# Column index row for the one-hot compare of the plain edge stage kept in PSUM instead of SBUF

A Trainium2 kernel in raw Bass, reviewed for correctness before it was run.

## The reference

~~~python
import numpy as np
import jax
import jax.numpy as jnp
def _softmax(x, axis=-1):
    return jax.nn.softmax(x, axis=axis)
def _gelu(x):
    return jax.nn.gelu(x, approximate=True)
def _silu(x):
    return jax.nn.silu(x)
def _sigmoid(x):
    return jax.nn.sigmoid(x)
def _layernorm(x, axis=-1, eps=1e-05):
    m = jnp.mean(x, axis=axis, keepdims=True)
    v = jnp.var(x, axis=axis, keepdims=True)
    return (x - m) / jnp.sqrt(v + eps)
def _scatter_add(tgt, idx, src, axis=0):
    return tgt.at[idx].add(src)
def _segment_sum(src, seg, n):
    return jax.ops.segment_sum(src, seg, n)
kernel_name = 'mk_gnn_preln_d4_gnn_r16_561742'
def setup_inputs(seed: int=0):
    np.random.seed(seed)
    _w = jnp.asarray
    def _rec_inputs():
        import jax
        import jax.numpy as jnp
        _gk = jax.random.key(seed)
        x = -0.0003713 + 1 * jax.random.normal(jax.random.fold_in(_gk, 1), (6250, 256), jnp.float32)
        src = jax.random.randint(jax.random.fold_in(_gk, 2), (100000,), 0, 6250, jnp.int32)
        dst = jax.random.randint(jax.random.fold_in(_gk, 3), (100000,), 0, 6250, jnp.int32)
        _o = jnp.argsort(dst, stable=True)
        src = src[_o]
        dst = dst[_o]
        edge_attr_128 = -5.16925e-05 + 1.00005 * jax.random.normal(jax.random.fold_in(_gk, 11), (100000, 128), jnp.float32)
        edge_attr_32 = -5.25733e-05 + 1.00007 * jax.random.normal(jax.random.fold_in(_gk, 12), (100000, 32), jnp.float32)
        edge_weight = jax.random.uniform(jax.random.fold_in(_gk, 14), (100000,), jnp.float32, 0.0, 0.999998)
        return (x, src, dst, edge_attr_128, edge_attr_32, edge_weight)
    x, src, dst, edge_attr_128, edge_attr_32, edge_weight = _rec_inputs()
    def _L0_gnn_setup():
        import jax, jax.numpy as jnp
        import numpy as np
        N_NODES = 3125
        N_EDGES = 50000
        D_MODEL = 256
        NUM_HEADS = 8
        HEAD_DIM = D_MODEL // NUM_HEADS
        D_FF = 2 * D_MODEL
        NEG_SLOPE = 0.2
        BN_EPS = 1e-05
        def _batch_norm(h, g, b):
            mean = jnp.mean(h, axis=0)
            var = jnp.mean((h - mean) ** 2, axis=0)
            return (h - mean) * jax.lax.rsqrt(var + BN_EPS) * g + b
        key = jax.random.key(seed)
        ks = jax.random.split(key, 16)
        x = jax.random.normal(ks[0], (N_NODES, D_MODEL), dtype=jnp.float32)
        src = jax.random.randint(ks[1], (N_EDGES,), 0, N_NODES)
        off = jax.random.randint(ks[2], (N_EDGES,), 1, N_NODES)
        dst = (src + off) % N_NODES
        edge_index = jnp.stack([src, dst]).astype(jnp.int64)
        def lin(k, fi, fo):
            s = 1.0 / np.sqrt(fi)
            return jax.random.uniform(k, (fi, fo), jnp.float32, -s, s)
        inp = {'x': x, 'edge_index': edge_index, 'Wq': lin(ks[3], D_MODEL, D_MODEL), 'bq': jnp.zeros((D_MODEL,), jnp.float32), 'Wk': lin(ks[4], D_MODEL, D_MODEL), 'bk': jnp.zeros((D_MODEL,), jnp.float32), 'Wv': lin(ks[5], D_MODEL, D_MODEL), 'bv': jnp.zeros((D_MODEL,), jnp.float32), 'Wo': lin(ks[6], D_MODEL, D_MODEL), 'bo': jnp.zeros((D_MODEL,), jnp.float32), 'W1': lin(ks[7], D_MODEL, D_FF), 'b1': jnp.zeros((D_FF,), jnp.float32), 'W2': lin(ks[8], D_FF, D_MODEL), 'b2': jnp.zeros((D_MODEL,), jnp.float32), 'bn1_g': jnp.ones((D_MODEL,), jnp.float32), 'bn1_b': jnp.zeros((D_MODEL,), jnp.float32), 'bn2_g': jnp.ones((D_MODEL,), jnp.float32), 'bn2_b': jnp.zeros((D_MODEL,), jnp.float32)}
        return inp
    _L0_gnn_all = _L0_gnn_setup()
    _L0_gnn_in = {k: v for k, v in _L0_gnn_all.items() if k in ('Wq', 'bq', 'Wk', 'bk', 'Wv', 'bv', 'Wo', 'bo', 'W1', 'b1', 'W2', 'b2', 'bn1_g', 'bn1_b', 'bn2_g', 'bn2_b')}
    del _L0_gnn_all
    def _L1_gnn_setup():
        import jax, jax.numpy as jnp
        import numpy as np
        PI = float(np.pi)
        CUTOFF = 5.0
        N_NODES, N_EDGES = (3125, 31250)
        HIDDEN, FILTERS, RADIAL = (256, 128, 32)
        key = jax.random.key(seed)
        ks = jax.random.split(key, 12)
        inv = lambda f: 1.0 / np.sqrt(f)
        return {'x': jax.random.normal(ks[0], (N_NODES, HIDDEN), jnp.float32), 'rbf': jax.random.normal(ks[1], (N_EDGES, RADIAL), jnp.float32), 'dists': jax.random.uniform(ks[2], (N_EDGES,), jnp.float32), 'edge_index': jax.random.randint(ks[3], (2, N_EDGES), 0, N_NODES, jnp.int64), 'W_n2m': jax.random.uniform(ks[4], (FILTERS, HIDDEN), jnp.float32, -inv(HIDDEN), inv(HIDDEN)), 'b_n2m': jnp.zeros((FILTERS,), jnp.float32), 'W_r2m': jax.random.uniform(ks[5], (FILTERS, RADIAL), jnp.float32, -inv(RADIAL), inv(RADIAL)), 'b_r2m': jnp.zeros((FILTERS,), jnp.float32), 'W_lin1': jax.random.uniform(ks[6], (FILTERS, FILTERS), jnp.float32, -inv(FILTERS), inv(FILTERS)), 'W_lin2': jax.random.uniform(ks[7], (FILTERS, FILTERS), jnp.float32, -inv(FILTERS), inv(FILTERS)), 'b_lin2': jnp.zeros((FILTERS,), jnp.float32), 'W_m2n': jax.random.uniform(ks[8], (HIDDEN, FILTERS), jnp.float32, -inv(FILTERS), inv(FILTERS))}
    _L1_gnn_all = _L1_gnn_setup()
    _L1_gnn_in = {k: v for k, v in _L1_gnn_all.items() if k in ('W_n2m', 'b_n2m', 'W_r2m', 'b_r2m', 'W_lin1', 'W_lin2', 'b_lin2', 'W_m2n')}
    del _L1_gnn_all
    def _L2_gnn_setup():
        import jax, jax.numpy as jnp
        import numpy as np
        N_NODES = 3125
        N_EDGES = 50000
        IN_DIM = 256
        OUT_DIM = 256
        HEADS = 1
        EDGE_DIM = 128
        NEG_SLOPE = 0.01
        key = jax.random.key(seed)
        ks = jax.random.split(key, 8)
        x = jax.random.normal(ks[0], (N_NODES, IN_DIM), dtype=jnp.float32)
        edge_index = jax.random.randint(ks[1], (2, N_EDGES), 0, N_NODES, dtype=jnp.int64)
        edge_attr = jax.random.normal(ks[2], (N_EDGES, EDGE_DIM), dtype=jnp.float32)
        hc = HEADS * OUT_DIM
        Wn = jax.random.normal(ks[3], (hc, IN_DIM), dtype=jnp.float32) / np.sqrt(IN_DIM)
        bn = jnp.zeros((hc,), dtype=jnp.float32)
        We = jax.random.normal(ks[4], (hc, EDGE_DIM), dtype=jnp.float32) / np.sqrt(EDGE_DIM)
        be = jnp.zeros((hc,), dtype=jnp.float32)
        attn = jax.random.normal(ks[5], (1, HEADS, OUT_DIM), dtype=jnp.float32) * np.sqrt(2.0 / (HEADS * OUT_DIM + 1))
        return {'x': x, 'edge_index': edge_index, 'edge_attr': edge_attr, 'Wn': Wn, 'bn': bn, 'We': We, 'be': be, 'attn': attn}
    _L2_gnn_all = _L2_gnn_setup()
    _L2_gnn_in = {k: v for k, v in _L2_gnn_all.items() if k in ('Wn', 'bn', 'We', 'be', 'attn')}
    del _L2_gnn_all
    def _L3_gnn_setup():
        import jax, jax.numpy as jnp
        import numpy as np
        N_NODES = 3125
        N_EDGES = 50000
        D_IN = 256
        D_OUT = 256
        key = jax.random.key(seed)
        k1, k2, k3 = jax.random.split(key, 3)
        x = jax.random.normal(k1, (N_NODES, D_IN), dtype=jnp.float32)
        edge_index = jax.random.randint(k2, (2, N_EDGES), 0, N_NODES, dtype=jnp.int64)
        W = jax.random.normal(k3, (D_IN, D_OUT), dtype=jnp.float32) * (1.0 / np.sqrt(D_IN))
        b = jnp.zeros((D_OUT,), dtype=jnp.float32)
        return {'x': x, 'edge_index': edge_index, 'W': W, 'b': b}
    _L3_gnn_all = _L3_gnn_setup()
    _L3_gnn_in = {k: v for k, v in _L3_gnn_all.items() if k in ('W', 'b')}
    del _L3_gnn_all
    return {'x': x, 'src': src, 'dst': dst, 'edge_attr_128': edge_attr_128, 'edge_attr_32': edge_attr_32, 'edge_weight': edge_weight, 'L0_gnn_Wq': _L0_gnn_in['Wq'], 'L0_gnn_bq': _L0_gnn_in['bq'], 'L0_gnn_Wk': _L0_gnn_in['Wk'], 'L0_gnn_bk': _L0_gnn_in['bk'], 'L0_gnn_Wv': _L0_gnn_in['Wv'], 'L0_gnn_bv': _L0_gnn_in['bv'], 'L0_gnn_Wo': _L0_gnn_in['Wo'], 'L0_gnn_bo': _L0_gnn_in['bo'], 'L0_gnn_W1': _L0_gnn_in['W1'], 'L0_gnn_b1': _L0_gnn_in['b1'], 'L0_gnn_W2': _L0_gnn_in['W2'], 'L0_gnn_b2': _L0_gnn_in['b2'], 'L0_gnn_bn1_g': _L0_gnn_in['bn1_g'], 'L0_gnn_bn1_b': _L0_gnn_in['bn1_b'], 'L0_gnn_bn2_g': _L0_gnn_in['bn2_g'], 'L0_gnn_bn2_b': _L0_gnn_in['bn2_b'], 'L1_gnn_W_n2m': _L1_gnn_in['W_n2m'], 'L1_gnn_b_n2m': _L1_gnn_in['b_n2m'], 'L1_gnn_W_r2m': _L1_gnn_in['W_r2m'], 'L1_gnn_b_r2m': _L1_gnn_in['b_r2m'], 'L1_gnn_W_lin1': _L1_gnn_in['W_lin1'], 'L1_gnn_W_lin2': _L1_gnn_in['W_lin2'], 'L1_gnn_b_lin2': _L1_gnn_in['b_lin2'], 'L1_gnn_W_m2n': _L1_gnn_in['W_m2n'], 'L2_gnn_Wn': _L2_gnn_in['Wn'], 'L2_gnn_bn': _L2_gnn_in['bn'], 'L2_gnn_We': _L2_gnn_in['We'], 'L2_gnn_be': _L2_gnn_in['be'], 'L2_gnn_attn': _L2_gnn_in['attn'], 'L3_gnn_W': _L3_gnn_in['W'], 'L3_gnn_b': _L3_gnn_in['b']}
def reference(x, src, dst, edge_attr_128, edge_attr_32, edge_weight, L0_gnn_Wq, L0_gnn_bq, L0_gnn_Wk, L0_gnn_bk, L0_gnn_Wv, L0_gnn_bv, L0_gnn_Wo, L0_gnn_bo, L0_gnn_W1, L0_gnn_b1, L0_gnn_W2, L0_gnn_b2, L0_gnn_bn1_g, L0_gnn_bn1_b, L0_gnn_bn2_g, L0_gnn_bn2_b, L1_gnn_W_n2m, L1_gnn_b_n2m, L1_gnn_W_r2m, L1_gnn_b_r2m, L1_gnn_W_lin1, L1_gnn_W_lin2, L1_gnn_b_lin2, L1_gnn_W_m2n, L2_gnn_Wn, L2_gnn_bn, L2_gnn_We, L2_gnn_be, L2_gnn_attn, L3_gnn_W, L3_gnn_b):
    import jax
    import jax.numpy as jnp
    def _L0_gnn_ref(x, edge_index, Wq, bq, Wk, bk, Wv, bv, Wo, bo, W1, b1, W2, b2, bn1_g, bn1_b, bn2_g, bn2_b):
        import jax, jax.numpy as jnp
        import numpy as np
        N_NODES = 3125
        N_EDGES = 50000
        D_MODEL = 256
        NUM_HEADS = 8
        HEAD_DIM = D_MODEL // NUM_HEADS
        D_FF = 2 * D_MODEL
        NEG_SLOPE = 0.2
        BN_EPS = 1e-05
        def _batch_norm(h, g, b):
            mean = jnp.mean(h, axis=0)
            var = jnp.mean((h - mean) ** 2, axis=0)
            return (h - mean) * jax.lax.rsqrt(var + BN_EPS) * g + b
        N = x.shape[0]
        Qh = (x @ Wq + bq).reshape(N, NUM_HEADS, HEAD_DIM)
        Kh = (x @ Wk + bk).reshape(N, NUM_HEADS, HEAD_DIM)
        Vh = (x @ Wv + bv).reshape(N, NUM_HEADS, HEAD_DIM)
        s = jnp.einsum('nhc,nhc->nh', Qh, Kh) / jnp.sqrt(jnp.float32(HEAD_DIM))
        loops = jnp.arange(N, dtype=edge_index.dtype)
        src = jnp.concatenate([edge_index[0], loops])
        dst = jnp.concatenate([edge_index[1], loops])
        alpha = jax.nn.leaky_relu(s[src] + s[dst], NEG_SLOPE)
        m = jax.ops.segment_max(alpha, dst, num_segments=N)
        e = jnp.exp(alpha - m[dst])
        denom = jax.ops.segment_sum(e, dst, num_segments=N)
        a = e / denom[dst]
        msg = Vh[src] * a[:, :, None]
        attn = jax.ops.segment_sum(msg, dst, num_segments=N).reshape(N, D_MODEL)
        h = attn @ Wo + bo
        h = x + h
        h = _batch_norm(h, bn1_g, bn1_b)
        h2 = jax.nn.relu(h @ W1 + b1) @ W2 + b2
        h = _batch_norm(h + h2, bn2_g, bn2_b)
        return h
    def _L1_gnn_ref(x, rbf, dists, edge_index, W_n2m, b_n2m, W_r2m, b_r2m, W_lin1, W_lin2, b_lin2, W_m2n):
        import jax, jax.numpy as jnp
        import numpy as np
        PI = float(np.pi)
        CUTOFF = 5.0
        N_NODES, N_EDGES = (3125, 31250)
        HIDDEN, FILTERS, RADIAL = (256, 128, 32)
        edge_attr = rbf @ W_r2m.T + b_r2m
        h = x @ W_n2m.T + b_n2m
        C = 0.5 * (jnp.cos(dists * (PI / CUTOFF)) + 1.0)
        W = edge_attr * C[:, None]
        h = h @ W_lin1.T
        msg = h[edge_index[0]] * W
        agg = jax.ops.segment_sum(msg, edge_index[1], num_segments=x.shape[0])
        h = agg @ W_lin2.T + b_lin2
        return h @ W_m2n.T
    def _L2_gnn_ref(x, edge_index, edge_attr, Wn, bn, We, be, attn):
        import jax, jax.numpy as jnp
        import numpy as np
        N_NODES = 3125
        N_EDGES = 50000
        IN_DIM = 256
        OUT_DIM = 256
        HEADS = 1
        EDGE_DIM = 128
        NEG_SLOPE = 0.01
        N = x.shape[0]
        H, C = (attn.shape[1], attn.shape[2])
        src, dst = (edge_index[0], edge_index[1])
        h = x @ Wn.T + bn
        e = edge_attr @ We.T + be
        xj = h[src].reshape(-1, H, C)
        ee = e.reshape(-1, H, C)
        a = jax.nn.leaky_relu(jnp.sum((xj + ee) * attn, axis=-1), NEG_SLOPE)
        m = jax.ops.segment_max(a, dst, num_segments=N)
        a = jnp.exp(a - m[dst])
        denom = jax.ops.segment_sum(a, dst, num_segments=N)
        a = a / (denom[dst] + 1e-16)
        msg = (xj * a[..., None]).reshape(-1, H * C)
        out = jax.ops.segment_sum(msg, dst, num_segments=N)
        return jax.nn.relu(out)
    def _L3_gnn_ref(x, edge_index, W, b):
        import jax, jax.numpy as jnp
        import numpy as np
        N_NODES = 3125
        N_EDGES = 50000
        D_IN = 256
        D_OUT = 256
        N = x.shape[0]
        loops = jnp.arange(N, dtype=edge_index.dtype)
        src = jnp.concatenate([edge_index[0], loops])
        dst = jnp.concatenate([edge_index[1], loops])
        deg = jax.ops.segment_sum(jnp.ones_like(dst, dtype=x.dtype), dst, num_segments=N)
        dinv = jax.lax.rsqrt(deg)
        norm = dinv[src] * dinv[dst]
        xw = jnp.matmul(x, W)
        msg = xw[src] * norm[:, None]
        agg = jax.ops.segment_sum(msg, dst, num_segments=N)
        return jax.nn.relu(agg + b)
    edge_index = jnp.stack([src, dst])
    h = jnp.maximum(_layernorm(x, axis=-1), 0.0)
    x = x + _L0_gnn_ref(h, edge_index, L0_gnn_Wq, L0_gnn_bq, L0_gnn_Wk, L0_gnn_bk, L0_gnn_Wv, L0_gnn_bv, L0_gnn_Wo, L0_gnn_bo, L0_gnn_W1, L0_gnn_b1, L0_gnn_W2, L0_gnn_b2, L0_gnn_bn1_g, L0_gnn_bn1_b, L0_gnn_bn2_g, L0_gnn_bn2_b)
    h = jnp.maximum(_layernorm(x, axis=-1), 0.0)
    x = x + _L1_gnn_ref(h, edge_attr_32, edge_weight, edge_index, L1_gnn_W_n2m, L1_gnn_b_n2m, L1_gnn_W_r2m, L1_gnn_b_r2m, L1_gnn_W_lin1, L1_gnn_W_lin2, L1_gnn_b_lin2, L1_gnn_W_m2n)
    h = jnp.maximum(_layernorm(x, axis=-1), 0.0)
    x = x + _L2_gnn_ref(h, edge_index, edge_attr_128, L2_gnn_Wn, L2_gnn_bn, L2_gnn_We, L2_gnn_be, L2_gnn_attn)
    h = jnp.maximum(_layernorm(x, axis=-1), 0.0)
    x = x + _L3_gnn_ref(h, edge_index, L3_gnn_W, L3_gnn_b)
    return x
_drawn_inputs = setup_inputs
def setup_inputs(seed=0):
    import zlib
    import numpy as np
    out = dict(_drawn_inputs(seed))
    spreads = {'L0_gnn_bq': (0.0, 0.8),
     'L0_gnn_bk': (0.0, 0.8),
     'L0_gnn_bv': (0.0, 2.0),
     'L0_gnn_bo': (0.0, 2.0),
     'L0_gnn_b1': (0.0, 0.538),
     'L0_gnn_b2': (0.0, 2.0),
     'L0_gnn_bn1_g': (1.0, 0.538),
     'L0_gnn_bn1_b': (0.0, 0.8),
     'L0_gnn_bn2_g': (1.0, 0.2),
     'L0_gnn_bn2_b': (0.0, 0.1),
     'L1_gnn_b_n2m': (0.0, 0.302),
     'L1_gnn_b_r2m': (0.0, 0.31),
     'L1_gnn_b_lin2': (0.0, 0.273),
     'L2_gnn_bn': (0.0, 0.1),
     'L2_gnn_be': (0.0, 2.0),
     'L3_gnn_b': (0.0, 0.1)}
    factors = {'edge_weight': 8.0, 'L0_gnn_Wq': 8.0, 'L0_gnn_Wk': 8.0}
    for name, (base, spread) in spreads.items():
        noise = np.random.default_rng([zlib.crc32(name.encode()), seed]).standard_normal(out[name].shape)
        drawn = base * np.exp(spread * noise) if base else spread * noise
        out[name] = jnp.asarray(drawn.astype(out[name].dtype))
    for name, factor in factors.items():
        out[name] = (out[name] * factor).astype(out[name].dtype)
    return out
~~~

## The kernel before

This version passed the check below.

Parts that the change does not touch are left out, as marked.

~~~python
from contextlib import ExitStack
import numpy as np
import concourse.bass as bass
from concourse import mybir
F32 = mybir.dt.float32
BF16 = mybir.dt.bfloat16
I32 = mybir.dt.int32
ALU = mybir.AluOpType
ACT = mybir.ActivationFunctionType
AX_X = mybir.AxisListType.X
DVE_ENGINE = mybir.EngineType.DVE
PE_ENGINE = mybir.EngineType.PE
SP_ENGINE = mybir.EngineType.SP
ACT_ENGINE = mybir.EngineType.Activation
POOL_ENGINE = mybir.EngineType.Pool
P = 128
N_NODES, N_EDGES = 6250, 100000
D = 256
HEADS, HEAD_DIM = 8, 32
FF = 512
FILTERS, RADIAL = 128, 32
EDGE_DIM = 128
NB = -(-N_NODES // P)
N_PAD = NB * P
LAST = N_NODES - (NB - 1) * P
TILES = -(-N_EDGES // P)
GROUPS = -(-TILES // P)
E_PAD = GROUPS * P * P
G = 8
RING = 4
BATCHES = -(-(TILES + NB - 1) // G)
TURNS = BATCHES // RING
STEPS = (BATCHES + 4) * G
HALF = STEPS // 2
SLOTS = G * P
NO_NODE = 1 << 24
BIG = 1e30
ROWS_OUT = 4
LN_EPS = BN_EPS = 1e-5
ATT0_SLOPE, ATT2_SLOPE = 0.2, 0.01
CUTOFF = 5.0
ROUNDER = 1.5 * 2.0 ** 23
ROW0 = D + HEADS
ACC_W = D + 2 * HEADS + 1
ROW2 = D + 2
CHUNK = 448
CHUNKS = N_PAD // CHUNK
CONST = {}
_at = 0
for _name, _w in (("iota_k", STEPS), ("iota_n", P), ("ident", P), ("tile", GROUPS), ("p_first", 1), ("p_last", 1)):
    CONST[_name] = (_at, _at + _w)
    _at += _w
CONST_W = _at
COLS = {}
# ... lines 55 to 59 left out
COLS_W = _at
# ... lines 61 to 78 left out
def build(nc, inp, out):
    top = ExitStack()
    with top:
        carriers = nc.alloc_semaphore("carriers")
        held = []
        def sem(name):
            held.append(nc.alloc_semaphore(name))
# ... lines 86 to 90 left out
        def sb(stack, name, shape, dt=F32):
            return stack.enter_context(nc.sbuf_tensor(name, shape, dt))
        def scratch(name, shape, dt=F32):
            return nc.dram_tensor(name, shape, dt, kind="Internal").ap()
# ... lines 95 to 100 left out
        banks = top.enter_context(nc.psum_tensor("banks", [P, 8, 512], F32))
        const = sb(top, "const", [P, CONST_W])
        cols = sb(top, "cols", [P, COLS_W])
        X = sb(top, "X", [P, NB, D])
# ... lines 105 to 126 left out
        ident = const_("ident")
        iota_n = const_("iota_n")
        def node_rows(ap, b):
            return ap[bass.ds(b * P, P), :]
        st = ExitStack()
        with st:
# ... lines 133 to 165 left out
            with nc.Block() as blk:
                at = {}
                @blk.vector
                def _(dve):
# ... lines 170 to 181 left out
                    dve.wait_ge(next_in, 16)
                    v.tensor_scalar(block_i[:, 0, :].unsqueeze(2), dst_i[:, :, 0:1], 7, None, ALU.arith_shift_right)
                    v.tensor_scalar(block_i[:, 1, :].unsqueeze(2), next_i[:, :, :], 7, None, ALU.arith_shift_right)
                    dve.wait_ge(const_in, 32)
                    now = step(v.tensor_copy(dst_f[:, :, :], dst_i[:, :, :]))
# ... lines 187 to 255 left out
                def _(sp):
# ... lines 257 to 266 left out
                    sp.dma_start(key_line[1:1 + GROUPS * P * P].rearrange("(g p e) -> p g e", p=P, e=P), key_row[:, :, :]).then_inc(key_out, 16)
                    sp.dma_start(key_line[0:1].unsqueeze(0), mark[:, :]).then_inc(key_out, 16)
                    sp.wait_ge(key_out, 32)
                    sp.dma_start(key_prev[:, :, :], key_line[0:GROUPS * P * P].rearrange("(g p e) -> p g e", p=P, e=P)).then_inc(key_back, 16)
                    sp.wait_ge(restart_ready, 1)
                    sp.dma_start(restart_line[0:GROUPS * P * P].rearrange("(g p e) -> p g e", p=P, e=P), restart[:, :, :]).then_inc(restart_out, 16)
                    sp.dma_start(restart_line[GROUPS * P * P:].unsqueeze(0), mark_b[:, :]).then_inc(restart_out, 16)
                    sp.wait_ge(restart_out, 32)
                    with nc.allow_non_contiguous_dma(reason="one word of each batch"):
                        sp.dma_start(goes_on_b[:, :].unsqueeze(2), restart_line[0:(BATCHES + 1) * SLOTS].rearrange("(o j e) -> o j e", o=1, e=SLOTS)[:, :, 0:1]).then_inc(goes_on_in, 16)
                    sp.wait_ge(x_in, 16)
                    sp.wait_ge(bias_in, 16)
# ... lines 279 to 321 left out
        VAR_STEP, COEF_STEP = 3, 5
        def node_stage(tag, weights, weight_cols, load_extra, pe_mm, pe_mm2, dve_row, act_mid, pool_extra, table, row_w, row_init, extra_alloc):
            st = ExitStack()
            with st:
# ... lines 326 to 339 left out
                S = dict(w=w, h=h, hT=hT, row=row, extra=extra, product=product, row_ready=row_ready, chain=chain, mid_product=mid_product,
# ... lines 341 to 489 left out
        def keep_own(pool, b, u, S):
            pool.wait_ge(S["row_ready"], ready(b))
            nc.gpsimd.tensor_copy(acc[:, bass.ds(b, 1), 0:D].squeeze(1), S["row"][:, u, :]).then_inc(S["row_taken"], 1)
        def gather_batches(pool, table, width, rows, stage, staged, gathered, summed_tile, ahead):
            def gather(n, u):
                pool.wait_ge(summed_tile, summed(n - RING, G - 1))
                pool.sem_inc(carriers, 1)
                pool.wait_ge(staged, n + 1)
                pool.sem_inc(carriers, 1)
                for q in range(G):
# ... lines 500 to 506 left out
            for u in range(RING):
                pool.wait_ge(gathered[u], 16 * G * (TURNS + (u < ahead)))
        def stage_indices(act, n, u, stage, staged, gathered):
            if later(n, RING - 1):
                act.wait_ge(gathered[u], arrived(n - RING, u))
            nc.scalar.copy(stage[:, u, :], src_idx[:, bass.ds(n * G, G)]).then_inc(staged, 1)
        def arrived(n, u):
            return (n - u) * (16 * G // RING) + 16 * G
# ... lines 515 to 518 left out
        def summed(j, q):
            return (j + RING) * G + q + 1
        def sum_tile(pe, j, q, onehot, rows, summed_tile, added, width):
            pe.wait_ge(added, j * G + q + 1)
            nc.tensor.matmul(banks[:, 2 + q % 4, 0:width], onehot, rows, start=True, stop=True).then_inc(summed_tile, 1)
        def add_tile(dve, j, q, block, summed_tile, added, width):
            dve.wait_ge(summed_tile, summed(j, q))
            dve.wait_ge(added, j * G + q + 4)
            at = acc[:, bass.ds(block, 1), 0:width].squeeze(1)
            nc.vector.tensor_tensor(at, at, banks[:, 2 + q % 4, 0:width], ALU.add).then_inc(added, 1)
        def softmax_edges(tag, table, row_w, sum_w, heads):
            many = heads > 1
            slope = ATT0_SLOPE if many else ATT2_SLOPE
            GH = G * heads
            ring_w = max(row_w, sum_w)
            st = ExitStack()
            with st:
                rows = sb(st, f"{tag}_rows", [P, RING, G, ring_w])
                stage = sb(st, f"{tag}_stage", [P, RING, G], I32)
                hot = sb(st, f"{tag}_hot", [P, RING, G, P])
                apart = sb(st, f"{tag}_apart", [P, G, P])
                restart = sb(st, f"{tag}_restart", [heads, 2, SLOTS + 1], BF16)
# ... lines 541 to 554 left out
                restart_in = [sem(f"{tag}_restart_in{u}") for u in range(2)]
                (staged, apart_ready, hot_ready, val_ready, val_turned, scan_fwd, scan_ready, max_turned, leaky_ready, power_ready, ends_ready, exp_ready,
                 weighted, delta_ready, scale_ready, scaled, summed_tile, added, logit_ready) = (sem(f"{tag}_{n}") for n in (
                     "staged", "apart_ready", "hot_ready", "val_ready", "val_turned", "scan_fwd", "scan_ready", "max_turned", "leaky_ready",
                     "power_ready", "ends_ready", "exp_ready", "weighted", "delta_ready", "scale_ready", "scaled", "summed_tile", "added", "logit_ready"))
                if many:
                    hotT_psum, hotT_ready, dst_scores, sums_ready, own_ready = (sem(f"{tag}_{n}") for n in (
                        "hotT_psum", "hotT_ready", "dst_scores", "sums_ready", "own_ready"))
                scan_psum = banks[0:heads, 0:2, :].rearrange("h b e -> h (b e)")
                DST_AT, MAX_AT = 0, 128
                with nc.Block() as blk:
                    @blk.gpsimd
                    def _(pool):
                        gather_batches(pool, table, row_w, rows, stage, staged, gathered, summed_tile, 2)
                    @blk.sync
                    def _(sp):
# ... lines 571 to 581 left out
                    def _(act):
                        def one_hot(n, u):
                            if later(n):
                                act.wait_ge(hot_ready, n)
                            for q in range(G):
                                last = nc.scalar.activation(apart[:, q, :], iota_n, ACT.Abs, bias=dst_loc[:, bass.ds(n * G + q, 1)], scale=-1.0)
                            last.then_inc(apart_ready, 1)
                            act.wait_ge(apart_ready, n + 1)
                            nc.scalar.activation(hot[:, u, :, :], apart[:, :, :], ACT.Relu, bias=ones[:, 0:1], scale=-1.0).then_inc(hot_ready, 1)
                        def keep_hotT(n):
                            for g in range(G // 4):
# ... lines 593 to 600 left out
                        def exponent(n, u):
# ... lines 602 to 605 left out
                            else:
                                nc.scalar.activation(weight[:, u, :], power[:, 0, :], ACT.Exp).then_inc(exp_ready, 1)
                                act.wait_ge(hot_ready, n + 1)
                                act.wait_ge(exp_ready, n + 1)
                                act.wait_ge(summed_tile, summed(n - 2, G - 1))
                                for q in range(G):
                                    nc.scalar.activation(weighted_hot[:, u % 2, q, :], hot[:, u, q, :], ACT.Copy, scale=weight[:, u, q:q + 1]).then_inc(weighted, 1)
                            if many:
                                act.wait_ge(leaky_ready, n + 2)
# ... lines 615 to 621 left out
                        for n in range(RING):
                            stage_indices(act, n, n, stage, staged, gathered)
                        for n in range(3):
                            one_hot(n, n)
                        act.wait_ge(hot_ready, 3)
                        if many:
                            keep_hotT(0)
# ... lines 629 to 633 left out
                        with edge_turns(nc, ACT_ENGINE) as i:
                            for r in range(RING):
                                j = i * RING + r
                                stage_indices(act, j + RING, r, stage, staged, gathered)
                                if many:
                                    own_logit(j + 1)
# ... lines 640 to 644 left out
                    def _(pe):
                        pe.sem_inc(summed_tile, RING * G)
                        def turn_hot(n, u, g):
                            if g == 0:
                                pe.wait_ge(hot_ready, n + 1)
                                if later(n, 1):
                                    pe.wait_ge(scale_ready, n - 1)
                            if later(n) or g > 0:
                                pe.wait_ge(hotT_ready, n * (G // 4) + g)
                            for q in range(4 * g, 4 * g + 4):
                                last = nc.tensor.transpose(banks[:, 6, (q % 4) * P:(q % 4 + 1) * P], hot[:, u, q, :], ident)
                            last.then_inc(hotT_psum, 1)
                        def dst_side(n):
# ... lines 658 to 678 left out
                        def delta(n, u):
                            pe.wait_ge(hot_ready, n + 1)
                            pe.wait_ge(ends_ready, n + 1)
                            if later(n):
                                pe.wait_ge(scale_ready, n)
                            before, first = hot[:, (u - 1) % RING, G - 1, :], hot[:, u, 0, :]
                            nc.tensor.matmul(banks[:, 6, 0:heads], before, ends[:, u, 1, :], start=True, stop=False)
                            nc.tensor.matmul(banks[:, 6, 0:heads], first, ends[:, u, 0, :], start=False, stop=True).then_inc(delta_ready, 1)
                        def sums_of(j, u, q):
                            if many:
                                if q == 0:
                                    pe.wait_ge(weighted, j + 1)
                                by = hot[:, u, q, :]
                            else:
                                pe.wait_ge(weighted, j * G + q + 1)
                                by = weighted_hot[:, u % 2, q, :]
                            sum_tile(pe, j, q, by, rows[:, u, q, 0:sum_w], summed_tile, added, sum_w)
                        if many:
                            for n in range(2):
# ... lines 698 to 727 left out
                    def _(dve):
                        v = nc.vector
                        dve.sem_inc(scan_ready, 2)
                        dve.sem_inc(added, 4)
                        v.memset(maxes[:, :], 0.0).then_inc(scan_fwd, 1)
                        v.memset(leaky[:, :, :, :], 0.0)
                        v.memset(hot[:, RING - 1, :, :], 0.0)
                        if many:
                            v.memset(rows[:, :, :, ACC_W - 1:ACC_W], 1.0)
# ... lines 737 to 741 left out
                        def value(n, u):
# ... lines 743 to 747 left out
                            else:
                                v.tensor_tensor(sums[:, 0, :].unsqueeze(2), rows[:, u, :, D + 1:D + 2], edge_q[:, bass.ds(n * G, G)].unsqueeze(2), ALU.add).then_inc(logit_ready, 1)
                                dve.wait_ge(logit_ready, n + 1)
                                v.scalar_tensor_tensor(val[:, :], sums[:, 0, :], slope, sums[:, 0, :], ALU.mult, ALU.max).then_inc(val_ready, 1)
# ... lines 752 to 778 left out
                        def powers(n, u):
                            dve.wait_ge(leaky_ready, n + 2)
                            if many:
                                v.tensor_tensor(power[:, :, :], leaky[:, u, 0:2, :], leaky[:, u, 2, :].unsqueeze(1).broadcast_to([P, 2, GH]),
                                                ALU.subtract).then_inc(power_ready, 1)
                                return
                            v.tensor_scalar(ends[:, u, 0, :], leaky[:, u, 2, 0:1], same_first[:, bass.ds(n, 1)], None, ALU.mult)
                            v.tensor_scalar(ends[:, u, 1, :], leaky[:, (u - 1) % RING, 2, GH - 1:GH], same_last[:, bass.ds(n, 1)], None, ALU.mult).then_inc(ends_ready, 1)
                        def weigh(n, u):
                            dve.wait_ge(exp_ready, n + 1)
                            to = rows[:, u, :, 0:D].rearrange("p t (h c) -> p t h c", h=HEADS)
                            e = rows[:, u, :, D:ROW0].unsqueeze(3).broadcast_to([P, G, HEADS, HEAD_DIM])
                            v.tensor_tensor(to, to, e, ALU.mult).then_inc(weighted, 1)
                        def rescale(j, block):
                            dve.wait_ge(scale_ready, j + 1)
                            dve.wait_ge(added, j * G + 4)
                            if many:
                                num = acc[:, bass.ds(block, 1), 0:D].squeeze(1).rearrange("p (h c) -> p h c", h=HEADS)
                                den = acc[:, bass.ds(block, 1), D:D + 2 * HEADS].squeeze(1).rearrange("p (c h) -> p c h", c=2)
                                v.tensor_tensor(num, num, scale_to[:, :].unsqueeze(2).broadcast_to([P, HEADS, HEAD_DIM]), ALU.mult)
                                v.tensor_tensor(den, den, scale_to[:, :].unsqueeze(1).broadcast_to([P, 2, HEADS]), ALU.mult).then_inc(scaled, 1)
                            else:
                                at = acc[:, bass.ds(block, 1), 0:sum_w].squeeze(1)
# ... lines 802 to 809 left out
                        if many:
                            logit(0, 0)
                        take_max(0, 0)
                        if many:
                            leak(0, 0)
                        powers(0, 0)
                        value(1, 1)
                        if many:
                            keep_dst()
                            weigh(0, 0)
                        with edge_turns(nc, DVE_ENGINE) as i:
                            for r in range(RING):
                                j, u, un, w = i * RING + r, r, (r + 1) % RING, (r + 1) % 2
                                blocks = load_blocks(DVE_ENGINE, j)
                                def add(q):
                                    add_tile(dve, j, q, blocks[q], summed_tile, added, sum_w)
                                rescale(j, blocks[0])
                                scan_on(j + 1, w)
                                add(0)
                                scan_back(j + 1, w)
                                add(1)
                                if many:
                                    logit(j + 1, un)
                                add(2)
                                take_max(j + 1, un)
                                add(3)
                                if many:
                                    leak(j + 1, un)
                                add(4)
                                powers(j + 1, un)
                                add(5)
                                value(j + 2, (r + 2) % RING)
                                add(6)
                                if many:
                                    keep_dst()
                                add(7)
                                if many:
                                    weigh(j + 1, un)
        def plain_edges(tag, table, width, filtered):
            st = ExitStack()
            with st:
                rows = sb(st, f"{tag}_rows", [P, RING, G, width])
                stage = sb(st, f"{tag}_stage", [P, RING, G], I32)
                hot = sb(st, f"{tag}_hot", [P, RING, G, P])
                if filtered:
                    scaled = sb(st, f"{tag}_scaled", [P, 2, G, RADIAL + 1])
                    edge_in = sb(st, f"{tag}_edge_in", [P, RING, G, EDGE_DIM + RADIAL])
                    scaledT = sb(st, f"{tag}_scaledT", [3 * (RADIAL + 1), 2, 3, P])
                    wr = sb(st, f"{tag}_wr", [3 * (RADIAL + 1), 3 * FILTERS])
                    we = sb(st, f"{tag}_we", [P, 2 * EDGE_DIM])
                    attn = sb(st, f"{tag}_attn", [P, 2, P])
                    we_attn = sb(st, f"{tag}_we_attn", [P, EDGE_DIM])
                    be_attn = sb(st, f"{tag}_be_attn", [P, 1])
                    logit_part = sb(st, f"{tag}_logit_part", [P, G, EDGE_DIM])
                gathered = [sem(f"{tag}_gathered{u}") for u in range(RING)]
                staged, hot_ready, summed_tile, added = (sem(f"{tag}_{n}") for n in ("staged", "hot_ready", "summed_tile", "added"))
                if filtered:
                    edge_ready = [sem(f"{tag}_edge_in{u}") for u in range(RING)]
                    (scaled_ready, turned, scaledT_ready, filters, filtered_rows, logits, products, w_in, attn_ready,
                     we_attn_psum, we_attn_ready) = (sem(f"{tag}_{n}") for n in (
                         "scaled_ready", "turned", "scaledT_ready", "filters", "filtered_rows", "logits", "products", "w_in",
                         "attn_ready", "we_attn_psum", "we_attn_ready"))
                    by_bank = ((0, 0, 3, 0), (1, 3, 6, 0), (0, 6, 7, 3), (1, 7, 8, 3))
                with nc.Block() as blk:
                    @blk.gpsimd
                    def _(pool):
                        gather_batches(pool, table, width, rows, stage, staged, gathered, summed_tile, 1)
                    if filtered:
                        @blk.sync
                        def _(sp):
                            for to, name in ((wr, "w_r2m"), (we, "we")):
                                sp.dma_start(to[:, :], inp[name]).then_inc(w_in, 16)
                            def load(n, u):
                                tiles = nc.values_load_multi_w_load_instructions(
                                    step_tile[0:1, bass.ds(n * G, G)], engines=[SP_ENGINE], min_val=0, max_val=TILES - 1,
                                    skip_runtime_bounds_check_because="clamped when they were made")[1]
                                sp.wait_ge(scaled_ready, n + 1)
                                sp.sem_inc(carriers, 1)
                                sp.wait_ge(logits, n + 1)
                                sp.sem_inc(carriers, 1)
                                for q in range(G):
                                    sp.dma_start(edge_in[:, u, q, :], inp["edge_attr"][bass.ds(tiles[q] * P, P), :]).then_inc(edge_ready[u], 16)
                            for n in range(2):
                                load(n, n)
                            with edge_turns(nc, SP_ENGINE) as i:
                                for r in range(RING):
                                    load(i * RING + r + 2, (r + 2) % RING)
                            for u in range(RING):
                                sp.wait_ge(edge_ready[u], 16 * G * (TURNS + (u < 2)))
                    @blk.scalar
                    def _(act):
                        if filtered:
                            act.sem_inc(scaledT_ready, 2)
                        def keep_scaledT(n, w):
                            act.wait_ge(turned, ready(n))
                            act.wait_ge(filters, free(n))
                            nc.scalar.copy(scaledT[:, w, :, :], banks[0:3 * (RADIAL + 1), 6 + w, 0:3 * P].rearrange("p (g e) -> p g e", g=3)).then_inc(scaledT_ready, 1)
                        for n in range(RING):
                            stage_indices(act, n, n, stage, staged, gathered)
                        if filtered:
                            keep_scaledT(0, 0)
                            keep_scaledT(1, 1)
                        with edge_turns(nc, ACT_ENGINE) as i:
                            for r in range(RING):
                                stage_indices(act, i * RING + r + RING, r, stage, staged, gathered)
                                if filtered:
                                    keep_scaledT(i * RING + r + 2, r % 2)
                    @blk.tensor
                    def _(pe):
                        pe.sem_inc(summed_tile, RING * G)
                        if filtered:
                            pe.sem_inc(turned, 2)
                            pe.sem_inc(filters, 2)
                            pe.wait_ge(w_in, 32)
                            pe.wait_ge(attn_ready, 1)
                            for c0, c1, rhs in ((0, EDGE_DIM, lambda k: we[:, k * EDGE_DIM:(k + 1) * EDGE_DIM]), (EDGE_DIM, EDGE_DIM + 1, lambda k: col("be", k))):
                                for k in range(2):
                                    last = nc.tensor.matmul(banks[:, 2, c0:c1], attn[:, k, :], rhs(k), start=(k == 0), stop=(k == 1))
                            last.then_inc(we_attn_psum, 1)
                            pe.wait_ge(we_attn_ready, 1)
                        def turn_scaled(n, w):
                            pe.wait_ge(scaled_ready, n + RING + 1)
                            pe.wait_ge(scaledT_ready, free(n))
                            for g, q in enumerate((0, 3, 5)):
                                last = nc.tensor.transpose(banks[0:3 * (RADIAL + 1), 6 + w, g * P:(g + 1) * P],
                                                           scaled[:, w, q:q + 3, :].rearrange("p q c -> p (q c)"), ident)
                            last.then_inc(turned, 1)
                        def make_filters(n, w):
                            pe.wait_ge(scaledT_ready, ready(n))
                            if later(n):
                                pe.wait_ge(filtered_rows, n)
                            for bank, q0, q1, at in by_bank:
                                g, c = min(q0 // 3, 2), (q0 - (0, 3, 5)[min(q0 // 3, 2)])
                                last = nc.tensor.matmul(banks[:, bank, at * P:(at + q1 - q0) * P], scaledT[:, w, g, :],
                                                        wr[:, c * FILTERS:(c + q1 - q0) * FILTERS], start=True, stop=True)
                            last.then_inc(filters, 1)
                        def sums_of(j, u, q):
                            if q == 0:
                                if filtered:
                                    pe.wait_ge(filtered_rows, j + 1)
                                else:
                                    pe.wait_ge(gathered[u], arrived(j, u))
                                pe.wait_ge(hot_ready, j + 1)
                            sum_tile(pe, j, q, hot[:, u, q, :], rows[:, u, q, :], summed_tile, added, width)
                        if filtered:
                            turn_scaled(0, 0)
                            turn_scaled(1, 1)
                            make_filters(0, 0)
                        with edge_turns(nc, PE_ENGINE) as i:
                            for r in range(RING):
                                j, u = i * RING + r, r
                                for q in range(G // 2):
                                    sums_of(j, u, q)
                                if filtered:
                                    make_filters(j + 1, (r + 1) % 2)
                                for q in range(G // 2, G):
                                    sums_of(j, u, q)
                                if filtered:
                                    turn_scaled(j + 2, r % 2)
                    @blk.vector
                    def _(dve):
                        v = nc.vector
                        dve.sem_inc(added, 4)
                        if filtered:
                            dve.sem_inc(logits, RING)
                            dve.sem_inc(scaled_ready, RING)
                            for k in range(2):
                                last = v.tensor_scalar(attn[:, k, :], ones[:, :], col("attn", k), None, ALU.mult)
                            last.then_inc(attn_ready, 1)
                            dve.wait_ge(we_attn_psum, 1)
                            v.tensor_copy(we_attn[:, :], banks[:, 2, 0:EDGE_DIM])
                            v.tensor_copy(be_attn[:, :], banks[:, 2, EDGE_DIM:EDGE_DIM + 1]).then_inc(we_attn_ready, 1)
                            dve.wait_ge(we_attn_ready, 1)
                        def one_hot(n, u):
                            where = dst_loc[:, bass.ds(n * G, G)]
                            v.tensor_tensor(hot[:, u, :, :], iota_n.unsqueeze(1).broadcast_to([P, G, P]),
                                            where.unsqueeze(2).broadcast_to([P, G, P]), ALU.is_equal).then_inc(hot_ready, 1)
                        def scale_radial(n, u, w):
                            dve.wait_ge(edge_ready[u], arrived(n, u))
                            dve.wait_ge(turned, free(n))
                            by = cutoff[:, bass.ds(n * G, G)].unsqueeze(2)
                            v.tensor_copy(scaled[:, w, :, RADIAL:], by)
                            v.tensor_tensor(scaled[:, w, :, 0:RADIAL], edge_in[:, u, :, EDGE_DIM:], by.broadcast_to([P, G, RADIAL]), ALU.mult).then_inc(scaled_ready, 1)
                        def filter_rows(n, u, part):
                            if part == 0:
                                dve.wait_ge(gathered[u], arrived(n, u))
                                dve.wait_ge(filters, ready(n))
                            for bank, q0, q1, at in by_bank[2 * part:2 * part + 2]:
                                to = rows[:, u, q0:q1, :]
                                last = v.tensor_tensor(to, to, banks[:, bank, at * P:(at + q1 - q0) * P].rearrange("p (q f) -> p q f", q=q1 - q0), ALU.mult)
                            if part == 1:
                                last.then_inc(filtered_rows, 1)
                        def logit_products(n, u):
                            dve.wait_ge(edge_ready[u], arrived(n, u))
                            dve.wait_ge(logits, n + RING)
                            v.tensor_tensor(logit_part[:, :, :], edge_in[:, u, :, 0:EDGE_DIM], we_attn[:, :].unsqueeze(1).broadcast_to([P, G, EDGE_DIM]), ALU.mult).then_inc(products, 1)
                        def edge_logits(n):
                            dve.wait_ge(products, n + 1)
                            v.tensor_reduce(edge_q[:, bass.ds(n * G, G)], logit_part[:, :, :], AX_X, ALU.add).then_inc(logits, 1)
                        one_hot(0, 0)
                        if filtered:
                            for n in range(2):
                                scale_radial(n, n, n)
                                logit_products(n, n)
                                edge_logits(n)
                            for part in range(2):
                                filter_rows(0, 0, part)
                        with edge_turns(nc, DVE_ENGINE) as i:
                            for r in range(RING):
                                j, u, un, u2 = i * RING + r, r, (r + 1) % RING, (r + 2) % RING
                                blocks = load_blocks(DVE_ENGINE, j)
                                def add(q):
                                    add_tile(dve, j, q, blocks[q], summed_tile, added, width)
                                if filtered:
                                    logit_products(j + 2, u2)
                                add(0)
                                if filtered:
                                    edge_logits(j + 2)
                                add(1)
                                one_hot(j + 1, un)
                                add(2)
                                if filtered:
                                    filter_rows(j + 1, un, 0)
                                add(3)
                                if filtered:
                                    filter_rows(j + 1, un, 1)
                                add(4)
                                if filtered:
                                    scale_radial(j + 2, u2, r % 2)
                                for q in range(5, G):
                                    add(q)
# ... lines 1041 to 1064 left out
        BN_VAR_STEP = 2
# ... lines 1066 to 1068 left out
        def layer0_tail():
            st = ExitStack()
            with st:
                RT = sb(st, "RT", [P, 2, N_PAD])
# ... lines 1073 to 1078 left out
        def attention_out(RT, part, whole, scaling):
            st = ExitStack()
            with st:
# ... lines 1082 to 1095 left out
                DEG_STEP = 2
                with nc.Block() as blk:
# ... lines 1098 to 1154 left out
                    def _(dve):
# ... lines 1156 to 1167 left out
                        link(v.reciprocal(per_node[:, 0, :], per_node[:, 0, :]))
                        link(v.tensor_tensor(own[:, :, :], acc[:, :, D + HEADS:D + 2 * HEADS], per_node[:, 0, :].unsqueeze(2).broadcast_to([P, NB, HEADS]), ALU.mult))
                        link(v.tensor_tensor(own[:, :, :], own[:, :, :], per_node[:, 1, :].unsqueeze(2).broadcast_to([P, NB, HEADS]), ALU.add))
                        link(v.tensor_tensor(share[:, :, :], acc[:, :, D:ROW0], own[:, :, :], ALU.add))
                        dve.wait_ge(root, 1)
                        v.reciprocal(dinv[:, :], per_node[:, 2, :])
                        link(v.reciprocal(share[:, :, :], share[:, :, :]))
                        def by_head(ap, b):
                            return ap[:, bass.ds(b, 1), :].squeeze(1).unsqueeze(2).broadcast_to([P, HEADS, HEAD_DIM])
                        def split(ap):
                            return ap.rearrange("p (h c) -> p h c", h=HEADS)
# ... lines 1179 to 1198 left out
        def feed_forward(RT, part, whole, scaling):
            st = ExitStack()
            with st:
# ... lines 1202 to 1207 left out
                M = FF // P
# ... lines 1209 to 1407 left out
        def gcn_out():
            st = ExitStack()
            with st:
                part = sb(st, "gc_part", [P, 2, D])
                part_ready, updated, out_done = (sem(f"gc_{n}") for n in ("part_ready", "updated", "out_done"))
                OUT = 4
# ... lines 1414 to 1455 left out
def constants():
# ... lines 1457 to 1460 left out
    part("iota_k")[:] = np.arange(STEPS)
    part("iota_n")[:] = p
    part("ident")[:] = np.eye(P)
    part("tile")[:] = np.arange(GROUPS) * P + p[:, None]
# ... lines 1465 to 1467 left out
def kernel(**inputs):
# ... lines 1469 to 1510 left out
    inp = {n: nc.dram_tensor(f"in_{n}", v.shape, mybir.dt.from_np(v.dtype), kind="ExternalInput").ap() for n, v in arrays.items()}
    out = nc.dram_tensor("out", (N_NODES, D), F32, kind="ExternalOutput").ap()
# ... lines 1513 to 1516 left out
~~~

## The change

The plain edge stage builds its one-hot matrices on VectorE by comparing a row of column numbers with each edge's local destination. The change copies that row once into the 128 columns of PSUM bank 6 that the stage leaves free, and the compare reads it from there. The compare then has only one SBUF input, so it should no longer take the SBUF read interface that VectorE shares with GpSimd, which is generating gather descriptors at the same time.

~~~diff
--- before.py
+++ after.py
@@ -861,9 +861,9 @@
                     we_attn = sb(st, f"{tag}_we_attn", [P, EDGE_DIM])
                     be_attn = sb(st, f"{tag}_be_attn", [P, 1])
                     logit_part = sb(st, f"{tag}_logit_part", [P, G, EDGE_DIM])
                 gathered = [sem(f"{tag}_gathered{u}") for u in range(RING)]
-                staged, hot_ready, summed_tile, added = (sem(f"{tag}_{n}") for n in ("staged", "hot_ready", "summed_tile", "added"))
+                staged, hot_ready, summed_tile, added, columns_ready = (sem(f"{tag}_{n}") for n in ("staged", "hot_ready", "summed_tile", "added", "columns_ready"))
                 if filtered:
                     edge_ready = [sem(f"{tag}_edge_in{u}") for u in range(RING)]
                     (scaled_ready, turned, scaledT_ready, filters, filtered_rows, logits, products, w_in, attn_ready,
                      we_attn_psum, we_attn_ready) = (sem(f"{tag}_{n}") for n in (
@@ -969,8 +969,11 @@
                     @blk.vector
                     def _(dve):
                         v = nc.vector
                         dve.sem_inc(added, 4)
+                        columns = banks[:, 6, 512 - P:512]
+                        v.tensor_copy(columns, iota_n).then_inc(columns_ready, 1)
+                        dve.wait_ge(columns_ready, 1)
                         if filtered:
                             dve.sem_inc(logits, RING)
                             dve.sem_inc(scaled_ready, RING)
                             for k in range(2):
@@ -981,9 +984,9 @@
                             v.tensor_copy(be_attn[:, :], banks[:, 2, EDGE_DIM:EDGE_DIM + 1]).then_inc(we_attn_ready, 1)
                             dve.wait_ge(we_attn_ready, 1)
                         def one_hot(n, u):
                             where = dst_loc[:, bass.ds(n * G, G)]
-                            v.tensor_tensor(hot[:, u, :, :], iota_n.unsqueeze(1).broadcast_to([P, G, P]),
+                            v.tensor_tensor(hot[:, u, :, :], columns.unsqueeze(1).broadcast_to([P, G, P]),
                                             where.unsqueeze(2).broadcast_to([P, G, P]), ALU.is_equal).then_inc(hot_ready, 1)
                         def scale_radial(n, u, w):
                             dve.wait_ge(edge_ready[u], arrived(n, u))
                             dve.wait_ge(turned, free(n))
~~~

## The check

The check is the build for the chip, then a run in the instruction-level simulator with its race detector on. The run must end, and the outputs must be finite and agree with the reference within bounds. The ways it can end:

A. it passes
B. a data race: two accesses to the same memory (SBUF, PSUM or DRAM) that nothing orders, a PSUM bank conflict among them
C. a semaphore race: a wait that different increments can meet, or an increment or clear that is not ordered with a wait and can change what the wait sees
D. deadlock or hang: instructions wait on each other for ever, whether the build finds the cycle, the simulator stops, or the run times out
E. NaN or inf turns up in an output or on the way
F. wrong values: finite, but they differ from the reference by more than the check allows
G. a read of memory that was never written or still holds another tile's data, or an access out of bounds
H. the build refuses the kernel: no space, an operand or instruction that the hardware rules do not allow, or a check of the builder such as low-precision accumulation
I. the chip stops the program with an error

## The review, before the run

**Shapes and values.** `columns = banks[:, 6, 512 - P:512]` is [128, 128] fp32. It is broadcast exactly as `iota_n` was. The compare has one PSUM and one SBUF input, which VectorE allows. The copy is fp32 to fp32, so 0..127 stay exact and numerics do not change.

**Initialisation.** `v.tensor_copy(columns, iota_n).then_inc(columns_ready, 1)` is followed by a wait for 1 on the same engine. There is one increment and one wait per call, outside the loop. The semaphore name carries the tag, so the two calls do not collide. No cyclic wait is added.

**Unfiltered call.** Sums use banks `2 + q % 4`, that is 2 to 5. Nothing else in the block touches bank 6. Safe.

**Filtered call, bytes.** `turn_scaled` writes `banks[0:99, 6 + w, 0:384]`, and `columns` is 384:512, so no byte is overwritten. The transposes clear written-bits over the bank but not data. The old code already relies on this: `by_bank` starts a second matmul at column 384 of bank 0 and then reads columns 0:384.

**Filtered call, PE write against DVE read of bank 6.**
- `one_hot(j+1)` precedes `scale_radial(j+2)` on VectorE. `turn_scaled(j+2)` waits `scaled_ready >= n + RING + 1`, which is j+7. The count starts at 4, so that needs `scale_radial(j+2)`.
- In the other direction, `turn_scaled(j+1)` precedes `sums_of(j, u, 0)` on PE. `add(0)` of trip j waits for that sum, and `one_hot(j+1)` follows `add(1)`.
- In the prologue, `turn_scaled(0, 0)` waits for count 5, which comes after `one_hot(0, 0)`.

All PE/DVE pairs are therefore ordered.

**Filtered call, ACT read against DVE read of bank 6.** This place deserves the least trust. `keep_scaledT(n, w)` on ScalarE reads `banks[0:99, 6 + w, 0:384]`, which is bank 6 for every even n. Its waits are `turned` and `filters`, both from PE.

Take n = 2:
- PE runs `turn_scaled(2, 0)` at the end of trip 0. ScalarE may then start `keep_scaledT(2, 0)`.
- PE goes on to `sums_of(1, 1, 0)` and `sums_of(1, 1, 1)`. They wait on `filtered_rows`, `hot_ready` and `added`, and none of these depends on `keep_scaledT(2, 0)`.
- VectorE in trip 1 does `add(0)`, `edge_logits(3)`, `add(1)`, then `one_hot(2, 2)`, which reads bank 6.
- The first VectorE wait that depends on ScalarE's copy is `dve.wait_ge(filters, ready(n))` in `filter_rows(2, 2, 0)`. It comes after `one_hot(2, 2)`.

So `keep_scaledT(2, 0)` and `one_hot(2, 2)` have no path between them in either direction. They use the same bank and the same quadrants from two engines. The pair recurs for every even batch.

The Trainium skill's "PSUM — Partial Sum Buffer" page says two engines may not access one bank and quadrant at once. It includes a ScalarE read against a VectorE read at disjoint columns; colliding reads mostly return wrong data.

Before the change, in this stage, banks 6 and 7 were read only by ScalarE and banks 0 to 5 only by VectorE. `one_hot` read SBUF, so the missing order was harmless.

In time the two are probably apart. The ScalarE copy is about half a microsecond, and VectorE has a product, a reduction and two adds to run first. That is slack and not an order, so a detector that follows semaphores would report the pair. The doubt is whether it counts two reads of one bank as a conflict. If it requires a write, this version passes.

**Other.** No SBUF is added. Two semaphores are added over the two calls, far from a likely limit. Gather, staging and edge loads are untouched, and `hot_ready` still counts one per batch.

Chances: A 37%, B 55%, C 1%, D 1%, E 1%, F 1%, G 2%, H 1%, I 1%.

Forecast: B.

## The result

The version failed with a data race.

~~~text
PsumBankConflict: PSUM bank conflict (core 0): DVE READ(banks) and the earlier Activation READ(banks) both use PSUM bank 6, partitions 0-31, and nothing orders them: the earlier instruction is Activation instruction #2447 and engine DVE is only synchronized with Activation instructions through #2445. Two engines may not access one 2048-byte PSUM bank within the same 32-partition quadrant at the same time, reads included and whether or not their bytes overlap (here partitions 0-98 on Activation and 0-127 on DVE): the bank is one single-ported RAM per partition and the hardware does not arbitrate. On trn2 the NEFF runs to completion and NRT reports TRAINIUM_NC_ERROR_TYPE_PSUM_COLLISION (NRT_EXEC_COMPLETED_WITH_ERR, code 1004), a colliding read can return corrupted data and a colliding Activation or DVE write is mostly dropped; measured for every pairing of a PE write, an Activation read or write and a DVE read or write in one block, clean across quadrants and across banks. Order the two with a semaphore wait, or put them on different banks. (neuron-cc's scheduler fences such pairs, in a pass concourse does not run; Tile serializes the accesses to each PSUM bank.)
Prior Instruction I-5279 : ACT TensorCopy wait:S[e1_filters]>=R[Activation_tmp_5276] out=[dt.float32@e1_scaledT_set:[[768, 99], [1, 384]]] in=[dt.float32@banks_set+3072:[[4096, 99], [1, 384]]]  update:S[e1_scaledT_ready]++1
Current Instruction I-5847 : DVE TensorTensor out=[dt.float32@e1_hot_set+2048:[[4096, 128], [1, 1024]]] in=[dt.float32@banks_set+3456:[[4096, 128], [0, 8], [1, 128]], dt.float32@dst_loc_set:R[DVE_tmp_5848][[864, 128], [1, 8], [0, 128]]] op=AluOpType.is_equal  update:S[e1_hot_ready]++1
~~~

## The repair

A later version passed the same check. Against the failing version:

~~~diff
--- before.py
+++ after.py
@@ -964,21 +964,22 @@
                                     make_filters(j + 1, (r + 1) % 2)
                                 for q in range(G // 2, G):
                                     sums_of(j, u, q)
                                 if filtered:
                                     turn_scaled(j + 2, r % 2)
                     @blk.vector
                     def _(dve):
                         v = nc.vector
                         dve.sem_inc(added, 4)
-                        columns = banks[:, 6, 512 - P:512]
-                        v.tensor_copy(columns, iota_n).then_inc(columns_ready, 1)
-                        dve.wait_ge(columns_ready, 1)
+                        columns = iota_n if filtered else banks[:, 6, 0:P]
+                        if not filtered:
+                            v.tensor_copy(columns, iota_n).then_inc(columns_ready, 1)
+                            dve.wait_ge(columns_ready, 1)
                         if filtered:
                             dve.sem_inc(logits, RING)
                             dve.sem_inc(scaled_ready, RING)
                             for k in range(2):
                                 last = v.tensor_scalar(attn[:, k, :], ones[:, :], col("attn", k), None, ALU.mult)
                             last.then_inc(attn_ready, 1)
                             dve.wait_ge(we_attn_psum, 1)
                             v.tensor_copy(we_attn[:, :], banks[:, 2, 0:EDGE_DIM])
                             v.tensor_copy(be_attn[:, :], banks[:, 2, EDGE_DIM:EDGE_DIM + 1]).then_inc(we_attn_ready, 1)
~~~

## Why

**The fault.** The change moved an operand of `one_hot` from SBUF into PSUM bank 6: `columns = banks[:, 6, 512 - P:512]`. In the filtered call that bank already has a reader on ScalarE. `keep_scaledT` copies `banks[0:3 * (RADIAL + 1), 6 + w, 0:3 * P]`, which is bank 6 whenever `w` is 0. The bytes are disjoint, columns 0 to 383 against 384 to 511, but the bank and quadrants are shared.

**The tool's numbers.** The ScalarE input is `banks_set+3072`, and 3072 = 6 × 512, so bank 6 column 0. It covers 99 partitions, which is 3 × (32 + 1). The VectorE input is `banks_set+3456`, and 3456 = 3072 + 384, so the same bank at column 384. The VectorE output is `e1_hot_set+2048`. One ring slot of `hot` is 8 × 128 = 1024 elements, so this is `u` = 2, which `one_hot(j + 1, un)` writes at `r` = 1. The ScalarE output starts at the base of `e1_scaledT_set`, so `w` = 0. This fits `keep_scaledT(n, 0)` against `one_hot(n, 2)` with n = 4i + 2.

**Why nothing orders them.** Take n = 2.
- PE issues `turn_scaled(2, 0)` at the end of trip 0, and ScalarE's `keep_scaledT(2, 0)` may then run. Its waits, `turned` and `filters`, are met by PE.
- VectorE in trip 1 reaches `one_hot(2, 2)` after `add(1)`. Those adds wait for PE sums, and PE's sums of batch 1 wait on `filtered_rows`, `hot_ready` and `added`. None of these carries ScalarE's copy of batch 2.
- The path that does carry it is `scaledT_ready`, then `make_filters(2, 0)`, then `dve.wait_ge(filters, ready(n))` in `filter_rows`. That wait stands after `one_hot(2, 2)`.

At that point VectorE knows ScalarE only through `keep_scaledT(1, 1)`, by way of `filter_rows(1, 1, 0)` in trip 0. In ScalarE's code the next two copies are the one in `stage_indices` and `keep_scaledT(2, 0)`. The gap from #2445 to #2447 fits that spacing, if the numbering counts these copies alone. The other bank 6 pairs are ordered: `one_hot(1, 1)` comes before `scale_radial(2)`, which `keep_scaledT(2, 0)` needs through PE, and `filter_rows(2, 2, 0)` comes before `one_hot(3, 3)`.

**The repair.** The line that removes the fault is `columns = iota_n if filtered else banks[:, 6, 0:P]`. In the filtered call the compare reads SBUF again, so VectorE no longer reads bank 6 in the loop. This is a cure: the conflicting access is gone.

The `if not filtered:` guard keeps the copy and its wait out of a call that no longer needs them. The prologue copy was not the unordered access, since PE and ScalarE reach bank 6 only after `scale_radial(0)`, which follows it. Moving the row from `512 - P:512` to `0:P` has nothing to do with the race: in the unfiltered call nothing else in the stage uses bank 6, and a column move within a bank changes no bank.

The price is that the filtered compare has two SBUF inputs again. Another cure would keep the PSUM row and make VectorE wait on `scaledT_ready` for batch n before each `one_hot` of even n from 2 on (not run). At n = 0 that wait would hang, since `keep_scaledT(0, 0)` needs `scale_radial(0)` through PE, and that follows `one_hot(0, 0)`.

**Not settled.** The message hides the turn i behind registers; n = 2 is the first pair the code allows. Whether the two reads would overlap in time is not shown.

## On a chip

Yes, if the two reads overlap in time: the Trainium skill's page "PSUM — Partial Sum Buffer" measured a ScalarE read against a VectorE read of one bank and quadrant raising the collision error, with colliding reads mostly returning wrong data even at disjoint columns. Here that would damage the one-hot matrices or the turned radial features, and so the sums. Whether they overlap in this kernel rests on timing, which nothing above shows.

## The review in hindsight

The review was right, and named the very pair in the message. The deciding step was to list every engine that touches bank 6, the reader on ScalarE included. It then looked for the first VectorE wait that depends on that reader: "The first VectorE wait that depends on ScalarE's copy is `dve.wait_ge(filters, ready(n))` in `filter_rows(2, 2, 0)`. It comes after `one_hot(2, 2)`."

Its weak point is the doubt that followed. "The doubt is whether it counts two reads of one bank as a conflict" left 37% on a pass, although the review had just cited the page's rule, which names reads against reads. The remark that "In time the two are probably apart" rests on an estimate of about half a microsecond that no run checked. It had no bearing on a missing order, as the review itself said.

## What to carry to other kernels

When an operand moves into a spare part of a PSUM bank, list every engine that reads or writes that bank, not just the columns, because two reads of one bank and quadrant by different engines conflict as well. For each pair, find the wait that carries one engine's access to the other and check that it stands before the second access in code order. A stage used in two modes needs the list for each mode: here bank 6 was free in the unfiltered call and shared in the filtered one.
